# A change to a kernel

A Trainium2 kernel in raw Bass. Each change is traced through the code before it is run; then its result is given, and at the end why.

## The inputs

From the reference program:

~~~python
kernel_name = 'mk_gnn_preln_d4_gnn_r8_3448a7'
~~~

The reference program's inputs, by name, type and shape:

~~~text
x: float32 [12500, 16]
src: int32 [412500]
dst: int32 [412500]
edge_attr_16: float32 [412500, 16]
edge_attr_6: float32 [412500, 6]
edge_attr_8: float32 [412500, 8]
edge_type_90: int32 [412500]
edge_weight: float32 [412500]
node_vec1: float32 [12500, 1]
L0_gnn_weight: float32 [16]
L0_gnn_self_loop_weight: float32 []
L1_gnn_W_msg_tp: float32 [16, 8, 16]
L1_gnn_W_msg_lin: float32 [16, 16]
L1_gnn_W_upd_tp: float32 [16, 16, 16]
L1_gnn_W_upd_lin: float32 [16, 16]
L2_gnn_Ws: float32 [16, 16]
L2_gnn_Wa: float32 [1, 48]
L2_gnn_weight: float32 [30, 16, 16]
L2_gnn_w_comp: float32 [90, 30]
L3_gnn_kW1: float32 [6, 128]
L3_gnn_kb1: float32 [128]
L3_gnn_kW2: float32 [128, 128]
L3_gnn_kb2: float32 [128]
L3_gnn_kW3: float32 [128, 256]
L3_gnn_kb3: float32 [256]
L3_gnn_root_W: float32 [4, 16, 16]
L3_gnn_root_b: float32 [4, 16]
~~~

## The kernel

This version passes the check below. Parts that the changes do not touch are left out, as marked.

~~~python
from contextlib import ExitStack, contextmanager
import numpy as np
import concourse.bass as bass
from concourse import mybir
F32 = mybir.dt.float32
I32 = mybir.dt.int32
BF16 = mybir.dt.bfloat16
F16 = mybir.dt.float16
F8 = mybir.dt.float8e4
ALU = mybir.AluOpType
ACT = mybir.ActivationFunctionType
AX = mybir.AxisListType.X
P = 128
N = 12500
E = 412500
D = 16
NQ = -(-N // P)
NP_ = P * NQ
C = 12
G = 4
GROUPS = C // G
HALVES = 2
RING = 4
T = -(-E // (P * C * HALVES)) * C * HALVES
EP = P * T
TURNS = T // (C * HALVES)
DD = D * D
# ... lines 28 to 30 left out
TURN_GROUPS = HALVES * GROUPS
GE = G * P
# ... lines 33 to 40 left out
RANGE = NP_ // OWNERS
BANK = 4
RCOLS = RANGE // BANK
KT = -(-RANGE // P)
PIECES = 3
LAST = RANGE - (KT - 1) * P
# ... lines 47 to 52 left out
HOT = C - ADDED
# ... lines 54 to 56 left out
class Chain:
    def __init__(self, eng, sem, base=0):
        self.eng, self.sem, self.base, self.n = eng, sem, base, 0
    def step(self, ins):
        ins.then_inc(self.sem, 1)
        self.n += 1
        self.eng.wait_ge(self.sem, self.base + self.n)
# ... lines 64 to 75 left out
def bcast(ap, axis, n):
    v = ap.unsqueeze(axis)
    return v.broadcast_to([n if k == axis else s for k, s in enumerate(v.shape)])
def build(nc, a, out):
    with ExitStack() as ctx:
        def sb(name, shape, dt=F32, where=ctx):
            return where.enter_context(nc.sbuf_tensor(unique(nc, name), shape, dt))
# ... lines 83 to 127 left out
        b3 = sb("b3", [P, DD])
# ... lines 129 to 148 left out
        SB = dict(locals())
# ... lines 150 to 231 left out
    c.step(dve.scalar_tensor_tensor(out=rest, in0=whole, scalar=-float(base), in1=key, op0=ALU.mult, op1=ALU.add))
# ... lines 233 to 321 left out
def rows_and_weights(nc, a, SB):
    with ExitStack() as ctx:
        def sb(name, shape, dt=F32):
            return ctx.enter_context(nc.sbuf_tensor(unique(nc, name), shape, dt))
# ... lines 326 to 335 left out
        p_col = ctx.enter_context(nc.psum_tensor(unique(nc, "p_col"), [P, 1], F32))
        with phase(nc, "rows_in", "types_in", "types_made", "rows_made", "rows_stored", "basis_in", "rep_made", "rel_summed",
# ... lines 338 to 341 left out
            def _(sp):
                sp.dma_start(ti[:, :], a["src_row"]).then_inc(rows_in, 16)
                sp.dma_start(types_i[:, :], a["edge_type_90"].rearrange("(p t) -> p t", p=P)).then_inc(types_in, 16)
                sp.wait_ge(rows_made, 1)
# ... lines 346 to 363 left out
            def _(pe):
# ... lines 365 to 369 left out
                mm = pe.matmul(p_col[:, :], wsr[:, :, :].rearrange("d o f -> d (o f)"), wa[:, 0:1], start=True, stop=True)
                mm.then_inc(rel_summed, 1)
            @block.vector
            def _(dve):
                c = Chain(dve, dve_step)
                dve.wait_ge(basis_in, 64)
                dve.tensor_copy(war[:, :, :], bcast(wa[:, :], 2, P)).then_inc(rep_made, 1)
                dve.tensor_copy(wsr[:, :, :], bcast(ws[:, :], 1, OWNERS)).then_inc(rep_made, 1)
# ... lines 378 to 385 left out
                dve.tensor_copy(range16[:, :], own[:, :]).then_inc(rows_made, 1)
# ... lines 387 to 389 left out
                for k in range(PIECES):
                    part = SB["wrel"][:, k, :].rearrange("r (o i) -> r i o", i=D)
                    c.step(dve.tensor_copy(part, back[:, :, :]))
                    if k < PIECES - 1:
                        c.step(dve.tensor_tensor(back[:, :, :], back[:, :, :], part, ALU.subtract))
def norm_by_vector(dve, c, SB, var_made, root_made):
# ... lines 396 to 399 left out
    c.step(dve.tensor_tensor(tmp3, x3, bcast(mean, 2, D), ALU.subtract))
# ... lines 401 to 405 left out
    c.step(dve.tensor_tensor(tmp3, tmp3, bcast(inv, 2, D), ALU.mult))
# ... lines 407 to 410 left out
def layernorm(nc, SB):
    with phase(nc, "var_made", "root_made", "dve_step") as (block, var_made, root_made, dve_step):
        @block.vector
        def _(dve):
            norm_by_vector(dve, Chain(dve, dve_step), SB, var_made, root_made)
# ... lines 416 to 450 left out
def edge_pass(nc, a, SB, kind, table):
    W = 32 if kind == "relational" else 16
    F = 32 if kind == "relational" else 16
    X = {"weighted": 4, "relational": C // 4, "kernel_net": 0, "kernel_kept": 4}[kind]
    FW = D + 1 if kind == "relational" else D
    fold = SB["fold_rel"] if kind == "relational" else SB["fold"]
    XH = -(-X // 4)
    XC = X * P // max(XH, 1)
# ... lines 459 to 462 left out
    copies = kind != "kernel_net"
# ... lines 464 to 467 left out
    with ExitStack() as ctx:
        def sb(name, shape, dt=F32):
            return ctx.enter_context(nc.sbuf_tensor(unique(nc, name), shape, dt))
# ... lines 471 to 479 left out
        if X:
            tparts = sb("tparts", [P, PIECES, KT, P], BF16)
# ... lines 482 to 489 left out
        if kind == "weighted":
            weights = sb("weights", [P, T])
# ... lines 492 to 494 left out
        if kind in ("relational", "kernel_net"):
            prod = sb("prod", [P, 2, G * DD])
        if kind == "kernel_kept":
            prod = sb("prod", [P, C * DD])
            rows_p = [ps(f"rows_p{k}", [P, 512])[:, 0:J0 * W] for k in range(HALVES)]
            w_in = sb("w_in", [P, HALVES, GROUPS, G * DD])
        elif kind != "weighted":
            wmat = [ps(f"wmat{k}", [P, G * DD]) for k in range(2)]
# ... lines 503 to 505 left out
            attr = sb("attr", [P, HALVES, C * D])
            eprod = sb("eprod", [P, C * D])
            esum = sb("esum", [P, C])
            emix = sb("emix", [P, C])
        if kind == "kernel_net":
            attr = sb("attr", [EDIM, HALVES, CE])
            h1p = [ps(f"h1p{k}", [P, GE]) for k in range(2)]
            h2p = [ps(f"h2p{k}", [P, GE]) for k in range(2)]
# ... lines 514 to 525 stand in the diff
            got_in, got_used = ([S[f"{n}{r}"] for r in range(RING)] for n in ("got_in", "got_used"))
            attr_in, attr_used, stored, place_in, range_in = (
                [S[f"{n}0"], S[f"{n}1"]] for n in ("attr_in", "attr_used", "stored", "place_in", "range_in"))
            kept_out = [S[f"kept{n}"] for n in range(GROUPS)]
            w_landed = [S[f"w_in{n}"] for n in range(HALVES * GROUPS)]
            w_made, w_used, dve_step, out_made = S["w_made"], S["w_used"], S["dve_step"], S["out_made"]
            @block.sync
            def _(sp):
                def load_whole():
                    for t in range(0, NEAR, 2):
                        sp.dma_start(whole[:, t, :].rearrange("r (o f) -> r o f", o=OWNERS), table_v[t * P:(t + 1) * P, :, :]).then_inc(S["near_in"], 16)
                    for t in range(NEAR, KT - 1, 2):
                        sp.dma_start(whole[:, t, :].rearrange("r (o f) -> r o f", o=OWNERS), table_v[t * P:(t + 1) * P, :, :]).then_inc(S["far_in"], 16)
                    sp.wait_ge(S["whole_clear"], 1)
                    for s in range(PIECES):
                        sp.dma_start(whole[s * LAST:(s + 1) * LAST, KT - 1, :].rearrange("r (o f) -> r o f", o=OWNERS),
                                     table_v[(KT - 1) * P:RANGE, :, :]).then_inc(S["far_in"], 16)
                def load(k, r, q, at):
                    i, b = q * (RING // HALVES) + r // HALVES, r % HALVES
                    first = at is not None and at < HALVES
                    if not first:
                        if kind in ("relational", "kernel_net"):
# ... lines 548 to 551 left out
                    if kind == "kernel_net":
                        sp.dma_start(attr[:, b, :], a["edge_attr_6"][:, bass.ts(k, CE)]).then_inc(attr_in[b], 16)
                    if kind == "kernel_kept":
                        for g in range(GROUPS):
                            if not first:
                                sp.wait_ge(w_used, k * 2 - (1 if g < GROUPS - 1 else 0))
# ... lines 558 to 564 left out
                    if kind == "kernel_net" and (at is None or at >= 1):
# ... lines 566 to 570 left out
                def clear_added(y0, y1):
                    for y in range(y0, y1):
                        sp.dma_start(SB["added"][y][0:NP_, :].rearrange("(p n t) f -> p n (t f)", p=P, t=FILL),
                                     bcast(SB["zero_b"][:, 0:2 * FILL * D].bitcast(F32), 1, NQ // FILL)).then_inc(S["added_clear"], 16)
                        sp.dma_start(SB["added"][y][NP_:NP_ + P, :], SB["zero_b"][:, 0:2 * D].bitcast(F32)).then_inc(S["added_clear"], 16)
                def keep(k, b, i):
                    for g in range(GROUPS):
                        sp.wait_ge(S["w_copied"], k * GROUPS + g + 3)
                        sp.dma_start(SB["kept"][b][bass.ds(i * GROUPS + g, 1), :, :].rearrange("k p w -> (k p) w"),
                                     wcopy[:, g, :]).then_inc(kept_out[g], 16)
# ... lines 581 to 589 left out
                if kind == "weighted":
                    sp.dma_start(weights[:, :], a["edge_weight"]).then_inc(S["weights_in"], 16)
# ... lines 592 to 601 left out
                if kind == "kernel_net":
                    keep(CHUNKS - 1, 1, TURNS - 1)
                    for g in range(GROUPS):
                        sp.wait_ge(kept_out[g], CHUNKS * 16)
# ... lines 606 to 609 left out
                if kind == "weighted":
                    sp.wait_ge(S["added_clear"], 16 * 2 * ADDED)
            @block.gpsimd
            def _(pool):
                def chunk(k, r, q, at):
                    if at is None or at >= RING:
                        if kind == "kernel_kept":
                            pool.wait_ge(S["rows_made"], k - RING + 1)
# ... lines 618 to 624 left out
            def _(pe):
                def in_place_sums(b, shares, opening=False):
                    for q in shares:
                        for t in SHARES[q]:
                            if opening and t == NEAR:
                                pe.wait_ge(S["far_parts"], 1)
                            for s in range(PIECES if t < KT - 1 else 1):
                                for h in range(XH):
                                    mm = pe.matmul(in_place[b][:, h, :], tparts[:, s, t, :], place_hot[:, b, t, h * XC:(h + 1) * XC],
                                                   start=(t == 0 and s == 0), stop=(t == KT - 1))
                        if q == GROUPS - 1:
                            mm.then_inc(S["in_place_made"], 1)
                def in_row_sums(k, b, at=None):
                    if kind == "kernel_kept":
                        if at != 0:
                            pe.wait_ge(w_used, k * 2)
# ... lines 641 to 643 left out
                    for j in range(X):
                        mm = pe.matmul(in_row[b][:, j * FW:(j + 1) * FW], picked[:, j * P:(j + 1) * P], fold[:, :], start=True, stop=True)
                    mm.then_inc(S["in_row_made"], 1)
# ... lines 647 to 660 left out
                if X:
                    pe.wait_ge(S["near_parts"], 1)
# ... lines 663 to 667 left out
                if kind == "weighted":
                    pe.matmul(hist[:, :], SB["zero_b"][:, 0:P], SB["zero_b"][:, 0:NQ], start=True, stop=False, skip_group_check=True)
                    def weighted_chunk(k, b, at):
                        fetch_ahead(k, b, at)
                        pe.wait_ge(S["hot_made"], k + 1)
                        for j in range(C):
                            mm = pe.matmul(hist[:, :], ohp[:, b, j, :], ohq[:, b, j, :], start=False, stop=False, skip_group_check=True)
                        mm.then_inc(S["hot_used"], 1)
# ... lines 676 to 682 stand in the diff
                                           start=(m == 0), stop=(m == len(moving_parts) - 1))
                    mm.then_inc(w_made, 1)
                if kind == "relational":
                    def relational_chunk(k, b, at):
                        pe.wait_ge(S["hot_made"], k + 1)
                        more = at is None or at + 1 < CHUNKS
                        for g in range(GROUPS):
                            if g == 0 and more:
                                pe.wait_ge(S["places_hot"], k + 2)
                            matrices(k * GROUPS + g, (b * GROUPS + g) % 2, onehot[:, b, g * GE:(g + 1) * GE],
                                     [SB["wrel"][:, m, :] for m in range(PIECES)])
# ... lines 694 to 702 left out
                def layer1(i, n):
                    b, g = divmod(n, GROUPS)
                    if g == 0:
                        pe.wait_ge(attr_in[b], (i + 1) * 16)
                    pe.wait_ge(S["h1_ready"], i * TURN_GROUPS + n + 1)
                    mm = pe.matmul(h1p[n % 2][:, :], SB["k1"][:, :], attr[:, b, g * GE:(g + 1) * GE], start=True, stop=True)
                    mm.then_inc(S["h1_made"], 1)
                def layer2(i, n):
                    pe.wait_ge(S["h1_ready"], i * TURN_GROUPS + n + 3)
                    pe.wait_ge(S["h2_ready"], i * TURN_GROUPS + n + 1)
                    pe.matmul(h2p[n % 2][:, :], SB["k2"][:, :], h1[:, n % 2, :], start=True, stop=True).then_inc(S["h2_made"], 1)
# ... lines 714 to 719 stand in the diff
                    layer1(i, 1)
                    layer2(i, 0)
                    for n in range(last):
                        if n + 2 < last:
                            layer1(i, n + 2)
                        if n + 1 < last:
                            layer2(i, n + 1)
                        layer3(i, n)
            @block.scalar
            def _(act):
                if kind == "kernel_net":
                    def gelu1(i, n):
                        act.wait_ge(S["h1_made"], i * TURN_GROUPS + n + 1)
                        act.wait_ge(S["h2_made"], i * TURN_GROUPS + n + 1)
                        act.activation(h1[:, n % 2, :], h1p[n % 2][:, :], ACT.Gelu_apprx_tanh, bias=SB["b1"][:, 0:1]).then_inc(S["h1_ready"], 1)
                    def gelu2(i, n):
# ... lines 736 to 741 stand in the diff
                        gelu1(i, 1)
                        gelu2(i, 0)
                        for n in range(last):
                            if n + 2 < last:
# ... lines 746 to 751 stand in the diff
                    if not first:
                        act.wait_ge(S["scanned"], k - 1)
                    act.activation(mask[:, b, :, :], bcast(contw[:, bass.ts(k, CW)], 1, F), ACT.Copy).then_inc(S["mask_made"], 1)
                def turn_out(k, b, i, first):
                    act.wait_ge(S["scanned"], k + 1)
                    if not first:
                        act.wait_ge(stored[b], i * 16)
                    act.activation(outb[:, b, :, :].rearrange("p j f -> p f j"), run[:, b, :, 1:CW], ACT.Copy).then_inc(out_made, 1)
                def rows_over(k, b, r, q, first):
                    act.wait_ge(got_in[r], (q + 1) * (16 * J0))
                    if not first:
                        act.wait_ge(w_used, k * 2 - 1)
                    act.activation(rows_p[b], got[:, r, 0:J0 * W], ACT.Copy).then_inc(S["rows_made"], 1)
# ... lines 765 to 768 left out
                def hot_rows(b, blocks=range(KT)):
                    for t in blocks:
                        ins = act.activation(place_hot[:, b, t, :], place_b[:, b, :], ACT.Abs_reciprocal_sqrt,
                                             bias=SB["far_lanes"][:, t:t + 1], scale=HOT_SLOPE, saturate=False)
                    if KT - 1 in blocks:
                        ins.then_inc(S["places_hot"], 1)
# ... lines 775 to 790 left out
                def load_whole():
                    for t in range(1, NEAR, 2):
                        act.dma_start(whole[:, t, :].rearrange("r (o f) -> r o f", o=OWNERS), table_v[t * P:(t + 1) * P, :, :]).then_inc(S["near_in"], 16)
                    for t in range(NEAR + 1, KT - 1, 2):
                        act.dma_start(whole[:, t, :].rearrange("r (o f) -> r o f", o=OWNERS), table_v[t * P:(t + 1) * P, :, :]).then_inc(S["far_in"], 16)
                load_whole()
                if kind == "weighted":
                    act.dma_start(SB["starts"][0:EP, :].rearrange("(p n t) f -> p n (t f)", p=P, n=CHUNKS),
                                  bcast(SB["zero_b"][:, 0:2 * C * D].bitcast(F32), 1, CHUNKS)).then_inc(S["cleared"], 16)
# ... lines 800 to 810 left out
                if kind == "weighted":
                    act.wait_ge(S["cleared"], 16)
            @block.vector
            def _(dve):
                early = 2
                if X:
                    dve.memset(whole[:, KT - 1, :], 0.0).then_inc(S["whole_clear"], 1)
                dve.memset(run[:, 1, :, :], 0.0).then_inc(S["run_cleared"], 1)
                dve.wait_ge(S["run_cleared"], 1)
                if kind != "weighted":
                    dve.sem_inc(w_used, 2)
# ... lines 822 to 827 stand in the diff
                        dve.wait_ge(w_made, (k - 1) * GROUPS)
                    dve.tensor_scalar(onehot[:, b, :], types[:, b, :], SB["iota_col"][0:RELS, 0:1], None, ALU.is_equal).then_inc(S["hot_made"], 1)
                def hot_places(i, b, first):
                    k = i * HALVES + b
                    if not first:
                        dve.wait_ge(S["hot_used"], i * HALVES + (b - 1))
                    for j in range(C):
                        t = bass.ds(k * C + j, 1)
                        dve.tensor_scalar(ohp[:, b, j, :], SB["iota_b"][:, :], SB["srange"][:, t], None, ALU.is_equal)
                        ins = dve.tensor_scalar(ohq[:, b, j, :], SB["iota_b"][:, 0:NQ], SB["splace"][:, t], None, ALU.is_equal)
                    ins.then_inc(S["hot_made"], 1)
# ... lines 839 to 854 left out
                def carry(k, b, c, at):
                    if at != 0:
                        dve.wait_ge(S["scanned"], k)
                    c.step(dve.tensor_copy(msg[:, b, :, 0:1], run[:, 1 - b, :, C:CW]))
                def scan(k, b, first):
                    dve.wait_ge(S["mask_made"], k + 1)
                    if not first:
                        dve.wait_ge(out_made, k - 1)
                    dve.tensor_tensor_scan(
                        run[:, b, :, :].rearrange("p f j -> p (f j)"), mask[:, b, :, :].rearrange("p f j -> p (f j)"),
                        msg[:, b, :, :].rearrange("p f j -> p (f j)"), 0.0, ALU.mult, ALU.add).then_inc(S["scanned"], 1)
# ... lines 866 to 870 left out
                def weighted_chunk(k, r, q, at):
                    i, b = q * (RING // HALVES) + r // HALVES, r % HALVES
                    first = at is not None and at < HALVES
                    c = Chain(dve, dve_step, base=k * 2)
# ... lines 875 to 883 left out
                    c.step(dve.tensor_tensor(msg[:, b, :, 1:CW], rows_v.rearrange("p j f -> p f j"), bcast(weights[:, bass.ts(k, C)], 1, F), ALU.mult))
# ... lines 885 to 887 left out
                def kept_chunk(k, r, q, at):
                    i, b = q * (RING // HALVES) + r // HALVES, r % HALVES
                    first = at is not None and at < HALVES
                    c = Chain(dve, dve_step, base=k * 3)
                    near, far = J0, X
                    prod_v = prod[:, :].rearrange("p (j o i) -> p j o i", j=C, o=D)
                    w_v = w_in[:, b, :, :].rearrange("p g (j o i) -> p (g j) o i", j=G, o=D)
                    dve.wait_ge(S["rows_made"], k + 1)
                    for g in range(GROUPS - 1):
                        dve.wait_ge(w_landed[b * GROUPS + g], i * 16 + 16)
                    dve.tensor_tensor(prod_v[:, 0:near, :, :], w_v[:, 0:near, :, :],
                                      bcast(rows_p[b].rearrange("p (j f) -> p j f", f=W), 2, D), ALU.mult).then_inc(w_used, 1)
# ... lines 900 to 904 left out
                    dve.tensor_tensor(prod_v[:, near:C, :, :], w_v[:, near:C, :, :],
                                      bcast(in_row[b].rearrange("p (j f) -> p j f", f=FW), 2, D), ALU.mult).then_inc(w_used, 1)
                    carry(k, b, c, at)
                    dve.wait_ge(w_used, k * 2 + 3)
                    c.step(dve.tensor_reduce(message_columns(b, 0, near), prod_v[:, 0:near, :, :], AX, ALU.add))
                    dve.wait_ge(w_used, k * 2 + 4)
# ... lines 911 to 913 left out
                def matrix_chunk(k, r, q, at):
                    i, b = q * (RING // HALVES) + r // HALVES, r % HALVES
                    first = at is not None and at < HALVES
                    c = Chain(dve, dve_step, base=k * per_chunk)
                    rows_v = got[:, r, :].rearrange("p (j f) -> p j f", f=W)
                    s0 = i * TURN_GROUPS + b * GROUPS
                    idx_ahead(k, r, q, at)
                    if kind == "kernel_net":
                        c.step(dve.tensor_copy(mask[:, b, :, :], bcast(contw[:, bass.ts(k, CW)], 1, F)))
                    else:
                        dve.wait_ge(attr_in[b], (i + 1) * 32)
                        av = attr[:, b, :].rearrange("p (j f) -> p j f", f=D)
                        c.step(dve.tensor_tensor(eprod[:, :].rearrange("p (j f) -> p j f", f=D), av, bcast(SB["wvec"][:, D:2 * D], 1, C), ALU.mult))
                        c.step(dve.tensor_reduce(esum[:, :], eprod[:, :].rearrange("p (j f) -> p j f", f=D), AX, ALU.add))
                    dve.wait_ge(got_in[r], (q + 1) * (16 * J0))
                    def product(g):
# ... lines 930 to 949 stand in the diff
                        dve.wait_ge(w_used, s0 + g + 1 + 2)
                        c.step(dve.tensor_reduce(message_columns(b, g * G, G),
                                                 prod[:, s2, :].rearrange("p (j o i) -> p j o i", j=G, o=D), AX, ALU.add))
                    product(0)
                    for g in range(1, GROUPS):
                        if kind == "relational" and g == GROUPS - -(-X // G):
                            fetch(k, b, r)
# ... lines 957 to 967 left out
                    if kind == "relational":
                        c.step(dve.tensor_tensor(msg[:, b, D:2 * D, 1:CW], msg[:, b, 0:D, 1:CW], bcast(emix[:, :], 1, D), ALU.mult))
                    if copies:
                        scan(k, b, first)
                    else:
# ... lines 973 to 975 left out
                        dve.sem_inc(S["scanned"], 1)
# ... lines 977 to 982 left out
                per_chunk = {"relational": GROUPS + 5, "kernel_net": GROUPS + 3}.get(kind, 0)
                chunk = {"weighted": weighted_chunk, "kernel_kept": kept_chunk}.get(kind, matrix_chunk)
                def split_blocks(c, t0, t1):
# ... lines 986 to 988 left out
                    for s in range(1, PIECES):
                        c.step(dve.tensor_tensor(left, left, tparts[:, s - 1, t0:t1, :], ALU.subtract))
                        ins = dve.tensor_copy(tparts[:, s, t0:t1, :], left)
                        if s < PIECES - 1 or t1 == KT:
                            c.step(ins)
                    return ins
                def split_table():
                    c = Chain(dve, S["whole_step"])
                    dve.wait_ge(S["near_in"], 16 * NEAR)
                    split_blocks(c, 0, NEAR).then_inc(S["near_parts"], 1)
                    dve.wait_ge(S["far_in"], 16 * (KT - 1 - NEAR + PIECES))
                    split_blocks(c, NEAR, KT)
                    for s in range(1, PIECES):
                        r = slice(s * LAST, (s + 1) * LAST)
                        ins = dve.tensor_copy(tparts[r, 0, KT - 1, :], tparts[r, s, KT - 1, :])
                    ins.then_inc(S["far_parts"], 1)
                dve.wait_ge(S["first_in"], 16)
                for k in range(EARLY):
                    next_idx(k, k, 0, k)
                if X:
                    split_table()
                    dve.sem_inc(S["fetched"], 2)
                    dve.sem_inc(S["picked_made"], 1)
# ... lines 1012 to 1017 stand in the diff
                rounds(dve, chunk)
                dve.wait_ge(S["scanned"], CHUNKS)
                dve.tensor_copy(tail[:, 0:F], run[:, HALVES - 1, :, C:CW].rearrange("p f j -> p (f j)"))
                if kind == "weighted":
                    dve.wait_ge(S["hot_used"], TURNS * HALVES)
                    dve.tensor_copy(SB["inv_deg"][:, :], hist[:, :])
def node_slots(nc, SB):
    deg, node_at, stat = SB["inv_deg"], SB["node_at"], SB["stat"]
    incl, has, t2 = stat[:, 0, :], stat[:, 1, :], stat[:, 2, :]
    with ExitStack() as ctx:
# ... lines 1028 to 1030 left out
        with phase(nc, "scanned", "offset", "dve_step") as (block, scanned, offset, dve_step):
            @block.tensor
            def _(pe):
                pe.wait_ge(scanned, 1)
                pe.matmul(off[:, :], SB["upper"][:, :], incl[:, NQ - 1:NQ], start=True, stop=True).then_inc(offset, 1)
            @block.vector
            def _(dve):
                c = Chain(dve, dve_step)
# ... lines 1039 to 1041 left out
                dve.tensor_tensor_scan(incl, ones[:, :], deg[:, :], 0.0, ALU.mult, ALU.add).then_inc(scanned, 1)
# ... lines 1043 to 1047 left out
                c.step(dve.tensor_tensor(incl, incl, deg[:, :], ALU.subtract))
                c.step(dve.scalar_tensor_tensor(out=incl, in0=incl, scalar=off[:, 0:1], in1=spare[:, :], op0=ALU.add, op1=ALU.subtract))
# ... lines 1050 to 1073 left out
def rows_unsorted(nc, a, SB, table):
# ... lines 1075 to 1077 left out
    FOURS = T // G
    with ExitStack() as ctx:
        def sb(name, shape, dt=F32):
            return ctx.enter_context(nc.sbuf_tensor(unique(nc, name), shape, dt))
        whole = sb("table_whole", [P, KT, P])
        parts = sb("table_cuts", [P, PIECES, KT, P], BF16)
# ... lines 1084 to 1090 left out
        found = sb("found", [P, G * D])
        in_place = ctx.enter_context(nc.psum_tensor(unique(nc, "in_place"), [P, GE], F32))
        in_row = ctx.enter_context(nc.psum_tensor(unique(nc, "in_row"), [P, 512], F32))
        with phase(nc, "zeroed", "table_in", "key_in", "hot_made", "placed", "picked_made", "rows_made", "found_made", "stored", "dve_step") as (
                block, zeroed, table_in, key_in, hot_made, placed, picked_made, rows_made, found_made, stored, dve_step):
# ... lines 1096 to 1100 left out
            def _(sp):
                def turn(k, first):
# ... lines 1103 to 1106 left out
                    sp.dma_start(starts_v[:, bass.ts(k, G * D)], found[:, :]).then_inc(stored, 16)
# ... lines 1108 to 1115 left out
            def _(pe):
                def turn(k, first):
                    pe.wait_ge(hot_made, k + 1)
                    for t in range(KT):
                        for s in range(PIECES):
                            mm = pe.matmul(in_place[:, :], parts[:, s, t, :], hot[:, t, :],
                                           start=(t == 0 and s == 0), stop=(t == KT - 1 and s == PIECES - 1))
                    mm.then_inc(placed, 1)
                    pe.wait_ge(picked_made, k + 1)
                    for j in range(G):
                        mm = pe.matmul(in_row[:, j * D:(j + 1) * D], picked[:, j * P:(j + 1) * P], SB["fold"][:, 0:D], start=True, stop=True)
                    mm.then_inc(rows_made, 1)
# ... lines 1128 to 1130 left out
            def _(dve):
                def turn(k, first):
                    c = Chain(dve, dve_step, base=k * 4 + 2 * PIECES - 1)
# ... lines 1134 to 1136 left out
                    for t in range(KT):
                        ins = dve.tensor_scalar(hot[:, t, :], place[:, :], SB["lanes"][:, t:t + 1], None, ALU.is_equal)
                    ins.then_inc(hot_made, 1)
# ... lines 1140 to 1142 left out
                    dve.wait_ge(rows_made, k + 1)
                    if not first:
                        dve.wait_ge(stored, k * 16)
                    dve.tensor_copy(found[:, :], in_row[:, 0:G * D]).then_inc(found_made, 1)
                    assert c.n == 4, c.n
                with when(dve, SB, True):
                    dve.memset(whole[:, KT - 1, :], 0.0).then_inc(zeroed, 1)
                    dve.wait_ge(table_in, 16 * KT)
                    c = Chain(dve, dve_step)
                    c.step(dve.tensor_copy(parts[:, 0, :, :], whole[:, :, :]))
                    for s in range(1, PIECES):
# ... lines 1154 to 1157 left out
def edge_pass_scatter(nc, a, SB):
    SPLITS = 3
    with ExitStack() as ctx:
        result = SB["rows"][:, 0:RANGE]
        def sb(name, shape, dt=F32):
            return ctx.enter_context(nc.sbuf_tensor(unique(nc, name), shape, dt))
# ... lines 1164 to 1179 left out
        before = agg_b[:, HALVES * ADDED * P:(HALVES + 1) * ADDED * P].rearrange("p (y q) -> p y q", y=ADDED)
# ... lines 1181 to 1199 left out
        with ExitStack() as pctx:
            acc = [pctx.enter_context(nc.psum_tensor(unique(nc, f"acc{k}"), [P, 512], F32)) for k in range(BANK)]
            xrep = [pctx.enter_context(nc.psum_tensor(unique(nc, f"xrep{k}"), [P, GE], F32)) for k in range(2)]
            msg = pctx.enter_context(nc.psum_tensor(unique(nc, "msg"), [P, 512], F32))
# ... lines 1204 to 1206 left out
            with phase(nc, *names) as (block, *sems):
# ... lines 1208 to 1221 left out
                def _(sp):
                    def load(k, b, i, at):
# ... lines 1224 to 1228 left out
                        sp.dma_start(attr[:, b, :], bcast(a["edge_attr_8"][:, bass.ts(k, CE)], 0, D)).then_inc(attr_in[b], 16)
# ... lines 1230 to 1252 left out
                def _(pool):
                    def add(k, b, i, at):
                        pool.wait_ge(S["rows_made"], k + 1)
# ... lines 1256 to 1269 left out
                def _(pe):
                    for k in range(BANK):
                        pe.matmul(acc[k][:, 0:RCOLS], SB["zero_b"][:, 0:P], SB["zero_b"][:, 0:RCOLS], start=True, stop=False, skip_group_check=True)
                    def repeat_rows(k, b, g, at):
# ... lines 1274 to 1277 left out
                        for j in range(G):
                            x_j = rows_r[:, b, g * G + j, :, :].rearrange("p f j -> p (f j)")
                            mm = pe.transpose(xrep[(b * GROUPS + g) % 2][:, j * P:(j + 1) * P], x_j, SB["ident"][:, :])
                        mm.then_inc(S["xrep_made"], 1)
                    def messages(k, b, g, at):
# ... lines 1283 to 1285 left out
                        for j in range(G):
                            t = g * G + j
                            mm = pe.matmul(msg[:, t * D:(t + 1) * D], outer[:, (b * GROUPS + g) % 2, j * P:(j + 1) * P], SB["w_msg"][:, :], start=True, stop=True)
                        mm.then_inc(S["msg_made"], 1)
                    def scatter(k, b, j):
# ... lines 1291 to 1293 left out
                        for s in range(SPLITS):
                            for c in range(BANK):
                                mm = pe.matmul(acc[c][:, 0:RCOLS], spread[:, b, j, s, :], hot[:, b, j, c * RCOLS:(c + 1) * RCOLS],
                                               start=False, stop=False, skip_group_check=True)
                        if j == HOT - 1:
                            mm.then_inc(S["scattered"], 1)
                    def sum_same(k, b, at):
                        pe.wait_ge(S["same_made"], k + 1)
                        if at is None or at >= 1:
                            pe.wait_ge(S["rows_made"], k)
                        for y in range(ADDED):
                            mm = pe.matmul(summed_v[:, y, :, :], same[:, b, y, :], parts_v[:, b, :, HOT + y, :], start=True, stop=True)
                        mm.then_inc(S["same_summed"], 1)
# ... lines 1307 to 1335 left out
                def _(act):
                    def take_starts(k, b, i, at):
# ... lines 1338 to 1340 left out
                        act.activation(stf[:, b, :, 1:CW], st[:, b, :].rearrange("p (j f) -> p f j", f=D), ACT.Copy).then_inc(S["turned"], 1)
                        act.activation(mask[:, b, :, :], bcast(contw[:, bass.ts(k, CW)], 1, D), ACT.Copy).then_inc(S["mask_made"], 1)
                    def repeat(k, b, at):
# ... lines 1344 to 1346 left out
                        act.activation(rows_r[:, b, :, :, :], bcast(rows_f[:, b, :, 1:CW].rearrange("p f t -> p t f"), 3, EDGE8), ACT.Copy).then_inc(S["repeated"], 1)
# ... lines 1348 to 1363 left out
                def _(dve):
                    dve.tensor_scalar(lower[:, :], SB["iota_row"][:, :], SB["iota_col"][:, 0:1], None, ALU.is_lt).then_inc(S["lower_made"], 1)
                    dve.wait_ge(S["lower_made"], 1)
                    def fill(k, b, c, at):
                        dve.wait_ge(S["mask_made"], k + 1)
# ... lines 1369 to 1396 left out
                    def spread_out(k, b, c, at):
# ... lines 1398 to 1401 left out
                        for s in range(SPLITS):
                            ins = dve.tensor_tensor(
# ... lines 1404 to 1427 left out
                    def take_rows(k, b):
                        dve.wait_ge(S["same_summed"], k + 1)
                        dve.tensor_reduce(add_rows[:, b, :].rearrange("p (y f) -> p y f", f=D),
                                          summed_v.rearrange("p y s f -> p y f s"), AX, ALU.add).then_inc(S["rows_made"], 1)
# ... lines 1432 to 1482 left out
def settle(nc, a, SB, sums, F, kind, table, depth=None):
    SPLITS = 3
    HOTS = 8
# ... lines 1486 to 1493 left out
    with ExitStack() as ctx:
        def sb(name, shape, dt=F32):
            return ctx.enter_context(nc.sbuf_tensor(unique(nc, name), shape, dt))
# ... lines 1497 to 1512 left out
        acc = [ctx.enter_context(nc.psum_tensor(unique(nc, f"acc{k}"), [P, 512], F32)) for k in range(BANK)]
        tp = [ctx.enter_context(nc.psum_tensor(unique(nc, f"tp{k}"), [P, 512], F32)) for k in range(2)]
        pz = [ctx.enter_context(nc.psum_tensor(unique(nc, f"pz{k}"), [P, 512], F32))[:, 0:P] for k in range(2)]
        with phase(nc, "carried", "fix_spread", "fix_summed", "fix_copied", "all_in", "root_turned_p", "root_turned_s", "root_mapped", "root_taken",
# ... lines 1517 to 1576 left out
            def _(pe):
                def part_sums(part):
                    def scatter(k, first):
                        pe.wait_ge(spread_made, part * CHUNKS + k + 1)
                        for j in range(C):
                            pe.wait_ge(hot_made, (part * CHUNKS + k) * C + j + 1)
                            for s in range(SPLITS):
                                for c in range(BANK):
                                    mm = pe.matmul(acc[c][:, 0:RCOLS], spread[:, j, s, :], hot[:, j % HOTS, c * RCOLS:(c + 1) * RCOLS],
# ... lines 1586 to 1617 left out
            def _(dve):
                def part_sums(part):
                    def prepare(k, first):
# ... lines 1621 to 1625 left out
                        for o in range(OWNERS):
                            ins = dve.tensor_scalar(owner[:, o, :], owner_f[:, :], float(o), None, ALU.is_equal)
# ... lines 1628 to 1633 left out
                        for s in range(SPLITS):
                            ins = dve.tensor_tensor(
# ... lines 1636 to 1650 left out
                    for c in range(BANK):
                        ins = dve.tensor_copy(result[:, c * RCOLS:(c + 1) * RCOLS], acc[c][:, 0:RCOLS])
# ... lines 1653 to 1703 left out
def node_update_1(nc, SB):
# ... lines 1705 to 1708 left out
    with ExitStack() as ctx:
        aggT = ctx.enter_context(nc.sbuf_tensor(unique(nc, "aggT"), [P, 2, P], F32))
        linT = ctx.enter_context(nc.sbuf_tensor(unique(nc, "linT"), [P, 2, P], F32))
# ... lines 1712 to 1717 left out
        pm = [ctx.enter_context(nc.psum_tensor(unique(nc, f"upm{k}"), [P, 4 * DD], F32)) for k in range(2)]
        with phase(nc, "turned", "turn_taken", "mapped", "map_taken", "w_made", "w_used", "reduced", "silu_made",
# ... lines 1720 to 1725 left out
            def _(pe):
# ... lines 1727 to 1735 left out
                def matrices(n, half):
# ... lines 1737 to 1740 left out
                    for q in range(4 * half, min(4 * half + 4, places)):
                        mm = pe.matmul(pm[half][:, (q % 4) * DD:(q % 4 + 1) * DD], linT[0:w, n % 2, :], SB["bd_upd"][0:w, q, :], start=True, stop=True)
# ... lines 1743 to 1922 left out
~~~

## The check

Each version is built for the chip and then run in the instruction-level simulator with its race detector on. The run must end, and the outputs must be finite and agree with the reference within bounds. A version can fail by a data race, a semaphore race, a deadlock, NaN or inf, wrong values, a read of memory that it has not written, or a refusal by the build. The simulator fills memory that was never written with NaN and refuses most reads of bytes that still belong to an earlier tile.

## Change 1, to the kernel above

~~~diff
--- before.py
+++ after.py
@@ -514,12 +514,16 @@
             h1 = sb("h1", [KDIM, 2, GE])
             h2 = sb("h2", [KDIM, 2, GE])
             wcopy = sb("wcopy", [P, GROUPS, G * DD])
+            bias_left = sb("bias_left", [P, DD])
+            bias_piece = sb("bias_piece", [P, PIECES, DD], BF16)
+            bias_rows = sb("bias_rows", [PIECES * LAST, 2, DD], BF16)
+            bias_pick = sb("bias_pick", [PIECES * LAST, P], BF16)
         names = ["weights_in", "first_in", "src_in", "idx_made", "got_in0", "got_in1", "got_in2", "got_in3",
                  "got_used0", "got_used1", "got_used2", "got_used3", "attr_in0", "attr_in1",
                  "attr_used0", "attr_used1", "w_made", "w_used", "h1_made", "h1_ready", "h2_made", "h2_ready",
                  "hot_made", "hot_used", "out_made", "stored0", "stored1", "dve_step", "run_cleared", "turn_open", "fetch_open",
                  "place_in0", "place_in1", "range_in0", "range_in1", "places_hot", "in_place_made", "picked_made", "in_row_made", "fetched",
-                 "added_clear", "kept0", "kept1", "kept2", "kept3", "mask_made", "scanned", "cleared", "w_copied", "rows_made", "whole_clear", "near_in", "far_in", "whole_step", "near_parts", "far_parts",
+                 "added_clear", "kept0", "kept1", "kept2", "kept3", "mask_made", "scanned", "cleared", "w_copied", "bias_made", "rows_made", "whole_clear", "near_in", "far_in", "whole_step", "near_parts", "far_parts",
                  "w_in0", "w_in1", "w_in2", "w_in3", "w_in4", "w_in5", "w_in6", "w_in7"]
         with phase(nc, *names) as (block, *sems):
             S = dict(zip(names, sems))
@@ -676,7 +680,17 @@
                     whole_turns(weighted_chunk)
                     return
                 def matrices(s, s2, weights, moving_parts):
-                    pe.wait_ge(S["w_copied"] if kind == "kernel_net" else w_used, s + 1)
+                    pe.wait_ge(w_used, s + 1)
+                    if kind == "kernel_net":
+                        pe.wait_ge(S["w_copied"], s + 1)
+                        for h in range(0, G, 2):
+                            pe.matmul(wmat[s2][:, h * DD:(h + 2) * DD], bias_pick[:, :], bias_rows[:, :, :].rearrange("p n d -> p (n d)"),
+                                      start=True, stop=False, skip_group_check=True)
+                            for j in range(h, h + 2):
+                                mm = pe.matmul(wmat[s2][:, j * DD:(j + 1) * DD], weights[:, j * P:(j + 1) * P], moving_parts[0],
+                                               start=False, stop=True, skip_group_check=True)
+                        mm.then_inc(w_made, 1)
+                        return
                     for j in range(G):
                         for m, moving in enumerate(moving_parts):
                             mm = pe.matmul(wmat[s2][:, j * DD:(j + 1) * DD], weights[:, j * P:(j + 1) * P], moving,
@@ -714,6 +728,7 @@
                 def layer3(i, n):
                     pe.wait_ge(S["h2_ready"], i * TURN_GROUPS + n + 3)
                     matrices(i * TURN_GROUPS + n, n % 2, h2[:, n % 2, :], [SB["k3"][:, :]])
+                pe.wait_ge(S["bias_made"], 1)
                 last = TURN_GROUPS
                 with pe.Fori(0, TURNS) as i:
                     layer1(i, 0)
@@ -736,6 +751,14 @@
                         act.wait_ge(S["h2_made"], i * TURN_GROUPS + n + 3)
                         act.wait_ge(w_made, i * TURN_GROUPS + n + 1)
                         act.activation(h2[:, n % 2, :], h2p[n % 2][:, :], ACT.Gelu_apprx_tanh, bias=SB["b2"][:, 0:1]).then_inc(S["h2_ready"], 1)
+                    def copy_out(i, n, first):
+                        b, g = divmod(n, GROUPS)
+                        act.wait_ge(w_made, i * TURN_GROUPS + n + 3)
+                        if not first:
+                            act.wait_ge(kept_out[g], i * 32 + 16 * b)
+                        elif b:
+                            act.wait_ge(kept_out[g], 16)
+                        act.activation(wcopy[:, g, :], wmat[n % 2][:, :], ACT.Copy).then_inc(S["w_copied"], 1)
                     def turn(i, first):
                         last = TURN_GROUPS
                         gelu1(i, 0)
@@ -746,6 +769,7 @@
                                 gelu1(i, n + 2)
                             if n + 1 < last:
                                 gelu2(i, n + 1)
+                            copy_out(i, n, first)
                     turns(act, turn)
                     return
                 def spread_mask(k, b, first):
@@ -822,6 +846,23 @@
                 if kind == "kernel_net":
                     for n in ("h1_ready", "h2_ready", "h2_made", "w_made", "w_copied"):
                         dve.sem_inc(S[n], 2)
+                def bias_as_rows():
+                    c = Chain(dve, S["whole_step"])
+                    c.step(dve.memset(bias_rows[:, :, :], 0.0))
+                    c.step(dve.memset(bias_pick[:, :], 0.0))
+                    c.step(dve.tensor_copy(bias_left[:, :], SB["b3"][:, :]))
+                    for s in range(PIECES):
+                        c.step(dve.tensor_copy(bias_piece[:, s, :], bias_left[:, :]))
+                        if s < PIECES - 1:
+                            c.step(dve.tensor_tensor(bias_left[:, :], bias_left[:, :], bias_piece[:, s, :], ALU.subtract))
+                    for s in range(PIECES):
+                        r = slice(s * LAST, s * LAST + 1)
+                        c.step(dve.memset(bias_pick[r, :], 1.0))
+                        for n in range(2):
+                            ins = dve.tensor_copy(bias_rows[r, n, :], bias_piece[r, s, :])
+                            if s < PIECES - 1 or n == 0:
+                                c.step(ins)
+                    ins.then_inc(S["bias_made"], 1)
                 def hot_relations(k, i, b, at):
                     dve.wait_ge(attr_in[b], (i + 1) * 32)
                     if at is None or at >= HALVES:
@@ -930,20 +971,11 @@
                         s2 = (b * GROUPS + g) % 2
                         if kind == "kernel_net":
                             dve.wait_ge(w_made, s0 + g + 1 + early)
-                            if not first:
-                                dve.wait_ge(kept_out[g], i * 32 + 16 * b)
-                            elif b:
-                                dve.wait_ge(kept_out[g], 16)
-                            dve.tensor_tensor(wcopy[:, g, :].rearrange("p (j d) -> p j d", j=G), wmat[s2][:, :].rearrange("p (j d) -> p j d", j=G),
-                                              bcast(SB["b3"][:, :], 1, G), ALU.add).then_inc(S["w_copied"], 1)
-                            dve.wait_ge(S["w_copied"], s0 + g + 1 + early)
-                            w = wcopy[:, g, :]
                         else:
                             dve.wait_ge(w_made, s0 + g + 1)
-                            w = wmat[s2][:, :]
                         dve.tensor_tensor(
                             prod[:, s2, :].rearrange("p (j o i) -> p j o i", j=G, o=D),
-                            w.rearrange("p (j o i) -> p j o i", j=G, o=D),
+                            wmat[s2][:, :].rearrange("p (j o i) -> p j o i", j=G, o=D),
                             bcast(rows_v[:, g * G:(g + 1) * G, 0:D], 2, D), ALU.mult).then_inc(w_used, 1)
                     def reduce(g):
                         s2 = (b * GROUPS + g) % 2
@@ -1012,6 +1044,8 @@
                     pick(0, 0, 0, first=True)
                 if kind == "relational":
                     hot_relations(0, 0, 0, 0)
+                if kind == "kernel_net":
+                    bias_as_rows()
                 dve.wait_ge(S["src_in"], 16)
                 if kind == "weighted":
                     dve.wait_ge(S["weights_in"], 16)
~~~

### Trace

1. The diff, hunk by hunk.
 - Allocations: four SBUF tensors, `bias_left`, `bias_piece`, `bias_rows` and `bias_pick`, and one semaphore, `bias_made`.
 - `matrices` (PE): waits on both `w_used` and `w_copied`. For kernel_net it adds a bias matmul per half of `wmat[s2]`, then two accumulating matmuls.
 - PE prologue: `pe.wait_ge(S["bias_made"], 1)`.
 - ACT: new `copy_out`, from `wmat[n % 2]` to `wcopy[:, g, :]`, incrementing `w_copied`, called at the end of each trip.
 - DVE: new `bias_as_rows`. In `product` the add into `wcopy` is gone, and the multiply reads `wmat[s2]` in PSUM.
 - DVE prologue: calls `bias_as_rows()` before the `src_in` wait.

2. Shapes of the bias operands. NQ = 98 and NP_ = 12544. `OWNERS` stands in left-out lines, but `wsr` flattens "o f" to the P output rows of `p_col`, so OWNERS = 8 with D = 16. Then RANGE = 1568, KT = 13, LAST = 32 and PIECES*LAST = 96. The slices `s * LAST : s * LAST + 1` start at partitions 0, 32 and 64, all quadrant starts. Input and output of each copy share the partition. The operands are legal.

3. Does the bias come out right? `bias_pick` is one on rows 0, 32 and 64 and zero elsewhere; `bias_rows` holds the three bf16 pieces there, twice side by side. The product is piece0 + piece1 + piece2 on all 128 output rows. Earlier code added `SB["b3"]` to every edge row alike, so b3 repeats one vector over partitions and `bias_piece[r, s, :]` is the right row. Three bf16 pieces of an fp32 value recover it closely, which settles the value.

4. Written before read? Both 96-row tensors get a full memset, each passed through `c.step`. `bias_left`, all pieces and each subtract are stepped. Only the last copy lacks a step, and it increments `bias_made`, after everything else has completed. PE waits on that before its loop. `whole_step` is otherwise used by `split_table`, which runs only `if X`; X is 0 for kernel_net, so the chain's base of 0 holds.

5. Accumulation. `wmat[s2]` is [128, 1024] fp32, 4 KiB, two banks. For h = 0 the bias matmul covers columns 0 to 511, exactly one bank, with `start=True`; j = 0 and 1 follow with `start=False` in that bank. h = 2 does the same in the second bank. The Trainium skill's page on PSUM says that a start clears bits over its whole bank; here it precedes both accumulations of that bank and nothing later clears it. PE writes land in issue order. All 512 columns fit one matmul, and mixed bf16 and fp32 matmuls each have operands of one dtype. Sound.

6. Slots and counts for `wmat`. DVE opens `w_used`, `w_made` and `w_copied` with 2. For s = 0 and 1, PE needs 1 and 2, already present. For s = 2 it needs 3 on both: product 0 and copy 0. For s = 7 it needs 8 on both: product 5 and copy 5. Next turn s = 8 needs 9, product 6 and copy 6. Thus the overwrite waits for both readers. `mm.then_inc(w_made, 1)` fires once per s, giving s + 3, as `product` and `copy_out` expect.

7. `wcopy` reuse. At i = 0, b = 0 the slot is fresh. At b = 1, `kept_out[g]` must reach 16. At i = 1, b = 0 it is 32, and at b = 1 it is 48: 16 times the earlier chunks. SP's `keep` waits for `k * GROUPS + g + 3`, which is copy s's increment. Each slot has one store in flight, so no partial counts mix.

8. Can ACT's new waits close a cycle? On trip n, ACT does gelu1(n+2), gelu2(n+1), copy_out(n); PE does layer1(n+2), layer2(n+1), layer3(n). layer3(n) needs gelu2(n), from ACT's previous trip, copy n-2 and product n-2. copy_out(n) needs layer3(n), whose preceding layer2(n+1) needs gelu1(n+1), also earlier on ACT. At n = 4, copy_out needs the store of the previous chunk's group 0; SP issues `attr` for the chunk before the keep lines, and that keep needs only copies ACT has already issued. Lines 566 to 570 are left out, so their exact order is not visible. No cycle shows in the printed lines.

9. Mixed incrementers: `w_copied` now gets 2 from DVE and ones from ACT. PE passes `bias_made` first, which DVE raises after its `sem_inc`, and copy 0 depends on matrix 0. The opening increment is ordered before ACT's.

10. Space: the growth is 1024 + 1536 + 1024 + 256 = 3840 bytes a partition; the total cannot be formed from the printed lines. PSUM grows by nothing.

11. The two readers of `wmat`. ACT: `act.wait_ge(w_made, i * TURN_GROUPS + n + 3)`, then, in later chunks, `kept_out`, then a read of all of `wmat[n % 2]`. DVE: `dve.wait_ge(w_made, s0 + g + 1 + early)`, then a multiply reading all of `wmat[s2]`. With i = 0, n = 0 both wait for 3, and both read the same two banks over all 128 partitions. Does anything order them? `product` no longer waits on `w_copied`, and `copy_out` never waits on `w_used`. Only PE waits on both, for s + 2, and that comes after the two reads. Before the change DVE alone read `wmat`, and its multiply read `wcopy` in SBUF.

12. Do two reads matter? Values do not change by order. Yet the Trainium skill's page on PSUM says that ScalarE and VectorE reading one bank and quadrant at once collide, reads against reads included, with wrong data. Both engines are released by the same increment, so overlap is likely from s = 0 and recurs for each s. That meets the description of an unordered bank conflict.

13. Weighing. Arithmetic, counts, slots and waits close, and no deadlock or unwritten read shows. What stays open is the unordered pair of step 11: `act.activation(wcopy[:, g, :], wmat[n % 2][:, :], ...)` against the DVE multiply over `wmat[s2]`. Whether the detector counts two reads is the doubt; by the chip's rule it is a PSUM bank conflict. The forecast is a data race on the `wmat` banks, with a pass as the close alternative.

Verdict before the run: it fails with a data race (chance of passing: 45 in 100).

### Result

The version failed with a data race.

~~~text
PsumBankConflict: PSUM bank conflict (core 0): Activation READ(wmat0_11655) and the earlier DVE READ(wmat0_11655) both use PSUM bank 0, partitions 0-31, and nothing orders them: the earlier instruction is DVE instruction #19711 and engine Activation is only synchronized with DVE instructions through #19708.
Prior Instruction I-12893 : DVE TensorTensor wait:S[w_made_11685]>=3 out=[dt.float32@prod_11654_set:[[2048, 128], [1, 1024]]] in=[dt.float32@wmat0_11655_set:[[1024, 128], [1, 1024]], dt.float32@got_11649_set:[[768, 128], [16, 4], [0, 16], [1, 16]]] op=AluOpType.mult  update:S[w_used_11686]++1
Current Instruction I-12722 : ACT Activation wait:S[w_made_11685]>=3 out=[dt.float32@wcopy_11664_set:[[3072, 128], [1, 1024]]] in=[dt.float32@wmat0_11655_set:[[1024, 128], [1, 1024]], 0, 1, 0] func=ActivationFunctionType.Copy  update:S[w_copied_11717]++1
~~~

## Trying a fix

Step 11 found this fault, and step 12 the bank rule behind it: DVE #19711 multiplies from `wmat0_11655` and the ACT `Copy` reads it, both released by `w_made` at 3. ACT knows DVE only through #19708. Restoring the `w_copied` wait in `product` supplies the order, along an edge the kernel had before.

~~~diff
--- before.py
+++ after.py
@@ -972,4 +972,5 @@
                         if kind == "kernel_net":
                             dve.wait_ge(w_made, s0 + g + 1 + early)
+                            dve.wait_ge(S["w_copied"], s0 + g + 1 + early)
                         else:
                             dve.wait_ge(w_made, s0 + g + 1)
~~~

Count s + 3 is the opening 2 plus copies 0 to s, so product s starts after copy s. Copy s + 2 follows matrix s + 2, which waits for product s, so the next pair is ordered too. Copy s needs matrix s, hence only product s - 2: no cycle shows. The risk left is a fault the early stop hid, such as the bias values or the left-out store order; a pass is likely. Chance of passing: 88 in 100.

The patched version passed the check.

The pass confirms that no PSUM bank conflict, deadlock or wrong value is left in the check; the patched version was not run on a chip. The wait cures the fault. It gives up the overlap of product s with copy s and puts DVE behind the `kept_out` store again. "hence only product s - 2" says too much: copy s also waits on `act.wait_ge(kept_out[g], ...)`, and its matrix on `w_copied` and `h2_ready`; what SP does before the store behind `kept_out` stands partly in left-out lines. "along an edge the kernel had before" holds only for the text of the wait: in the first kernel it waited for DVE's own add, and as an order of ACT before DVE it is new.

## Why change 1 failed

The deciding rule, in the Trainium skill's page on PSUM, is that ScalarE and VectorE may not use one bank and quadrant at once, reads included. In the first kernel, for `kernel_net`, DVE alone read `wmat`, adding `b3` into `wcopy`, and multiplied from SBUF. A chip would be harmed when the reads overlap: that page measured this pairing raising `PSUM_COLLISION`, with wrong data. This kernel on a chip: not run.

The trace in hindsight. Step 11 decided it, with the earlier kernel's single reader named correctly. Steps 6 and 8 each miscount in passing, because `GROUPS` is 12 // 4 = 3 and `TURN_GROUPS` is 6: step 6 reads as if the next turn began at s = 8, where it begins at s = 6, and step 8 gives the second chunk's group 0 as n = 4, where it is n = 3. Neither slip touches the verdict. Recounted: step 6's products 0, 5 and 6 for s = 2, 7 and 8, step 7's 16, 32 and 48, and step 10's 3840 bytes all hold.

Step 13's doubt, whether the detector counts two reads, is settled: it does. Step 3's claim that `b3` repeats over partitions does not follow from the earlier add, which gives each partition its own row of `b3`, and the load of `b3` is left out; step 8 depends on SP lines left out, and step 5's single dtype on an unseen `k3`. The patched version keeps the bias matmuls unchanged and passes, which supports steps 3 to 5 in the simulator, and no deadlock showed. The trace named no second fault, and none appeared.

To carry over. When a change moves one consumer of a PSUM tile to another engine, list every remaining reader and writer of that bank in the same 32-partition quadrants, and find the wait that orders each pair of different engines among TensorE, ScalarE and VectorE. A shared wait on the matmul and a later PE wait on both do not order two reads.
